# A change to a kernel

A Trainium2 kernel in raw Bass. Each change is traced through the code before it is run; then its result is given, and at the end why.

## The inputs

From the reference program:

~~~python
kernel_name = 'mk_gps_d1_gnn_r8_c30f04'
~~~

The reference program's inputs, by name, type and shape:

~~~text
x: float32 [1250, 512]
src: int32 [20000]
dst: int32 [20000]
L0_gnn_eps: float32 []
L0_gnn_W1: float32 [512, 1024]
L0_gnn_b1: float32 [1024]
L0_gnn_g1: float32 [1024]
L0_gnn_be1: float32 [1024]
L0_gnn_W2: float32 [1024, 512]
L0_gnn_b2: float32 [512]
L0_gnn_g2: float32 [512]
L0_gnn_be2: float32 [512]
L0_mix_Wq: float32 [512, 512]
L0_mix_bq: float32 [512]
L0_mix_Wk: float32 [512, 512]
L0_mix_bk: float32 [512]
L0_mix_Wv: float32 [512, 512]
L0_mix_bv: float32 [512]
L0_mix_Wp: float32 [512, 512]
L0_mix_bp: float32 [512]
L0_ffn_hash_proj: float32 [4, 512, 64]
L0_ffn_W1: float32 [64, 512, 256]
L0_ffn_W2: float32 [64, 256, 512]
~~~

## The kernel

This version passes the check below. Parts that the changes do not touch are left out, as marked.

~~~python
import concourse.bass as bass
from concourse import mybir
from contextlib import ExitStack
import math
F32 = mybir.dt.float32
I32 = mybir.dt.int32
U32 = mybir.dt.uint32
BF16 = mybir.dt.bfloat16
F16 = mybir.dt.float16
F32R = mybir.dt.float32r
ALU = mybir.AluOpType
ACT = mybir.ActivationFunctionType
AX = mybir.AxisListType
N = 1250
NT = 10
D = 512
HID = 1024
NE = 20000
ET = 157
WIN = 28
WMAX, KSLOT = 44, 960
OHG = 4
SPREAD = 15
BATCH = [(0, 1), (1, 3), (3, 6), (6, 10)]
ROOTS = 2
NEWTON = 14
NX, NY = 5, 4
CH = [(0, 418), (418, 416), (834, 416)]
NEXP = 64
CAP = 156
FILL = 13
def rows(i):
    return min(128, N - 128 * i)
def window(t, m):
    a, b = 128 * t, min(128 * (t + m), NE)
    sigma = math.sqrt(128 * m) * N * max(a + b, 256) / (NE * NE)
    return 2 * math.ceil((N * (b * b - a * a) / (NE * NE) + 2 + 6 * sigma) / 2)
# ... lines 38 to 50 left out
GRP = edge_groups()
NG = len(GRP)
def front_schedule():
    due = []
    def at(t, *step):
        due.append((t, len(due), step))
# ... lines 57 to 134 left out
LATE = 3
GROUPS = [(0, 4), (4, 8), (8, NT)]
XAT_AFTER = [[], [0], [1, 2], [3]]
ARGMAX = [(0, 3), (3, 5), (5, 7), (7, 9), (9, NT)]
def route_order():
    order = [("lgp", i) for i in range(4)]
    for i in range(NT):
        order += [("lgp", i)] if i >= 4 else []
        order += [("lgt", i), ("lgc", i)]
        order += [("am", q) for q, (_, e) in enumerate(ARGMAX) if e == i + 1]
    for i in range(NT):
        order += [("rt", i), ("xac", i)]
    return order + [("pick",)]
def bank_plan(order):
    filled, plan = [0] * 8, {}
    def fill(key, *banks):
        for b in banks:
            filled[b] += 1
        plan[key] = [(b, filled[b]) for b in banks]
# ... lines 154 to 194 left out
    for key in keys:
        fill(key, nb % 8)
        nb += 1
    for key in ("below0", "below1", "slots", "most"):
        fill(key, nb % 8)
        nb += 1
# ... lines 201 to 206 left out
def expert_order():
    order = [("tr", 0), ("up", 0), ("tr", 1), ("up", 1), ("hid", 0), ("tr", 2), ("down", 0), ("hid", 1)]
    for r in range(2, 32):
        order += [("tr", r + 1)] if r + 1 < 32 else []
        order += [("up", r), ("down", r - 1), ("hid", r)]
    return order + [("down", 31)]
def eviction_order():
    order = expert_order()
    for r in range(32 - LATE, 31):
        order.remove(("down", r))
        order.insert(order.index(("hid", r + 1)) + 1, ("down", r))
    return order
def gnn_mix_moe(nc, x_in, edg_in, chk_in, wcol_in, low_in, w1g, w2g, wqkvp, hp_in, vec_in, brow_in, cst_in, we_in, out):
    xn_d = nc.dram_tensor("xn_rows", [N, D], F32, kind="Internal").ap()
    xx_d = nc.dram_tensor("xx_rows", [N, D], F32, kind="Internal").ap()
    y_d = nc.dram_tensor("y_rows", [2 * N, D], F32, kind="Internal").ap()
    with ExitStack() as ctx:
        def sb(name, shape, dt=F32):
            return ctx.enter_context(nc.sbuf_tensor(name, shape, dt))
        def sem(name):
            return ctx.enter_context(nc.semaphore("s_" + name))
        mm, transpose = nc.tensor.matmul, nc.tensor.transpose
        V, A, G = nc.vector, nc.scalar, nc.gpsimd
        SPLIT, END = 20240, 44204
        cuts = [0, 5000, 10000, SPLIT, 27896, 32896, 36992, END]
        with ExitStack() as names:
            ROUND = [names.enter_context(nc.sbuf_tensor(f"ROUND_{q}", [128, cuts[q + 1] - cuts[q]], F32R))
# ... lines 234 to 236 left out
        def big(first, size):
            return BIG1[:, first:first + size] if first < SPLIT else BIG2[:, first - SPLIT:first - SPLIT + size]
        def rounded(first, size):
            q = max(k for k in range(len(ROUND)) if cuts[k] <= first)
            return ROUND[q][:, first - cuts[q]:first - cuts[q] + size]
        def by(ap, k):
            return ap.rearrange("p (k n) -> p k n", k=k)
        XA = sb("XA", [128, NT, D])
        CST = sb("CST", [128, 743])
        VEC = sb("VEC", [128, 45])
        XG4 = sb("XG4", [128, D])
        KSUM = sb("KSUM", [128, D])
        KVB = sb("KVB", [128, 4, 128])
        KSB = sb("KSB", [128, 4, 128])
        EXTRA = sb("EXTRA", [128, 4096])
        KS32 = by(EXTRA[:, 2048:2176], 4)
        EDG = by(EXTRA[:, 2176:2176 + 2 * ET].bitcast(I32), 2)
        LOROW = sb("LOROW", [1, NG], I32)
        FLAG = sb("FLAG", [1, 4])
        FLAGI = sb("FLAGI", [1, 4], I32)
        EST = sb("EST", [128, 4])
        DC = sb("DC", [128, 2])
        IC = sb("IC", [128, 2], I32)
        ST = sb("ST", [128, NT, 6])
        MV = sb("MV", [128, NT, 2])
        RR = sb("RR", [128, NT])
        NM = sb("NM", [128, NT])
        RP1 = sb("RP1", [128, NT])
        BST = sb("BST", [128, 2, 3, 6])
        BMV = sb("BMV", [128, 2, 8])
        NEG1 = sb("NEG1", [128, 1])
        BQ1 = sb("BQ1", [128, 4])
        OPE = sb("OPE", [128, 1])
        EPS = sb("EPS", [128, 1])
        TRIB = sb("TRIB", [128, 128], BF16)
        ONEB = sb("ONEB", [128, 128], BF16)
        TIDX = sb("TIDX", [128, 32], I32)
        SCIDX = sb("SCIDX", [128, 32], I32)
        PS = ctx.enter_context(nc.psum_tensor("PS", [128, 8, 512], F32))
        IDN = CST[:, 0:128]
        TRI = CST[:, 128:256]
        IOTA = CST[:, 256:544]
        BD = CST[:, 544:672]
        VAL = CST[:, 672:682]
        AID = CST[:, 682:702]
        ONE = CST[:, 742:743]
# ... lines 283 to 286 left out
        XT, HTL, HTH = by(big(XT0, 5000), 4), by(rounded(XT0, 5000), 4), by(rounded(XT0 + 5000, 5000), 4)
        HTHf = HTH.bitcast(F32)
        XN, XNL, XNH = by(big(XN0, 5120), NT), by(rounded(XN0, 5120), NT), by(rounded(XN0 + 5120, 5120), NT)
        XNHf, XNLf = XNH.bitcast(F32), XNL.bitcast(F32)
        AT16 = by(big(AT0, 6250).bitcast(F16), NT)
        ATR = [rounded(AT0 + 6400 + 418 * s, 418) for s in range(3)]
        QT = by(big(QT0, 5000), 4)
        QZL, QZH = by(rounded(QT0, 5000), 4), by(rounded(RW0, 5000), 4)
        QZHf = QZH.bitcast(F32)
        GTS = by(big(KK0, 2048), 4)
        TMP = by(big(TM0, 2048), 4)
        WV = by(big(TM0, 2048), 4)
        WK, WQ = by(big(RW0, 2048), 4), by(big(RW0 + 2048, 2048), 4)
        PHI = [TMP[:, 0, :], TMP[:, 2, :], big(KK0, 512), big(KK0 + 512, 512)]
        BK, BP = big(BR0, 512), KSB[:, :, :].rearrange("p r e -> p (r e)")
        KEYOH = by(big(XT0 + 5000, OHG * KSLOT // 2).bitcast(F16), OHG)
        SRCOH = big(XT0 + 7240, OHG * 256).bitcast(F16).rearrange("p (g m w) -> p g m w", g=OHG, m=4)
        KEYF, SMF, NSM = (big(XT0 + 8264 + ET * q, ET) for q in range(3))
        IOTA16 = big(XT0 + 5000 + OHG * KSLOT // 2, NT * WMAX // 2).bitcast(F16)
        DIF = by(big(XT0 + 8884, 512).bitcast(F16), 8)
        WP = by(big(OH0, 2048), 4)
        CHK, WCOL = by(big(QT0 + 4100, 2 * ET).bitcast(I32), 2), big(QT0 + 4100 + 3 * ET, ET)
        NWV = by(big(QT0 + 4900, 16), 4)
        SELB = big(XT0 + 9868, 128)
        KBI, REL, ORD = (big(XT0 + 9396 + ET * q, ET) for q in range(3))
        FRWi = big(QT0 + 4100 + 2 * ET, ET)[0:1, :].bitcast(I32)
        ZR = [XG4[:, 0:418], KVB[:, :, :].rearrange("p r e -> p (r e)")[:, 0:418], XG4[:, 0:418]]
        ML, MH = by(rounded(AT0, 2048), 4), by(rounded(AT0 + 2048, 2048), 4)
# ... lines 315 to 325 left out
        HPX = by(big(XT0 + 5000, 1028), 4)
        HP = HPX[:, :, 0:256]
        ZERO = KVB[:, :, :].rearrange("p r e -> p (r e)")
        XNF = XN
        GXW = big(TM0, 512)
        OHW = big(TM0 + 512, 256)
        IOTAW = IOTA[:, 0:250]
        TM2 = by(big(41088, 2048), 4)
        RB = big(43136, 1024)
        RT = big(XT0, 4608)
        LG = big(41232, 2560).rearrange("p (a e) -> p a e", a=4 * NT)
        WIN1, WIN2 = (big(43792 + 160 * q, 160).rearrange("p (i a b) -> p i a b", i=NT, a=4) for q in range(2))
        IOTB, REV = big(44112, 32).bitcast(BF16), big(44144, 32).bitcast(BF16)
        AHL = big(44176, 20).bitcast(BF16)
        AHI, ALO = AHL[:, 0:20], AHL[:, 20:40]
        S1 = big(18316, 1924)
        off = [0]
        def scr(n):
            off[0] += n
            return S1[:, off[0] - n:off[0]]
        IOTAQ = scr(64).bitcast(F16)
        BEFORE = scr(16).rearrange("p (a b) -> p a b", a=4)
        SAME = scr(20)
        MX, IR, RANK = scr(40), scr(40), scr(40)
        PICK = scr(80).rearrange("p (i k h) -> p i k h", i=NT, k=2)
        REST = scr(20)
        SEL = scr(10).bitcast(BF16)
        SELI, ODDI = scr(20).bitcast(I32), scr(20).bitcast(I32)
        ODD, SIGN, BASE, PAIR = scr(20), scr(20), scr(20), scr(20)
        RAW, POSf, QS = scr(20), scr(20), scr(20)
        NM2, RSTD, VHX, SQX = scr(NT), scr(32), scr(32), scr(32)
        BSX = scr(12).rearrange("p (j a) -> p j a", j=2)
        MVX = scr(4).rearrange("p (j a) -> p j a", j=2)
        SHX, NWT = scr(2).bitcast(I32), scr(2)
        FIRST = scr(1)
        QP = scr(10).bitcast(F16)
        OHS = scr(320).bitcast(BF16).rearrange("p (i e) -> p i e", i=NT)
        EQB = scr(768).bitcast(BF16).rearrange("p (a e) -> p a e", e=NEXP)
        OHE = RT[:, 0:640].bitcast(BF16).rearrange("p (i k e) -> p i k e", i=NT, k=2)
        PRD = RT[:, 640:1920].rearrange("p (i k e) -> p i k e", i=NT, k=2)
        LQ = RT[:, 1920:3200].bitcast(BF16).rearrange("p (a q) -> p a q", a=20)
        RP, RPH, RPL = (RT[:, 3200 + 320 * q:3520 + 320 * q].bitcast(BF16).rearrange("p (a r) -> p a r", a=20)
                        for q in range(3))
        VIDX = RT[:, 4200:4264].rearrange("p (a r) -> p a r", a=2)
        XG = [TM2[:, 0, :], TM2[:, 1, :], TM2[:, 2, :], XG4[:, :], big(4608, D)]
        HG = S1[:, 900:1412].rearrange("p (s d) -> p s d", s=2)
        SQUARE = S1[:, 1412:1924]
        HT = TM2[:, 3, :].rearrange("p (s d) -> p s d", s=2)
        XTT = [a[:, :, :].rearrange("p r e -> p (r e)") for a in (KSB, KVB)]
        YS = [RB[:, 0:512], RB[:, 512:1024], KSUM[:, :], big(4096, D)]
        YL = big(20240, 10240).rearrange("p (i a d) -> p i a d", i=NT, a=2)
        HOT = by(rounded(KK0, 1250 * LATE), LATE)
        YHI, YLO = (by(rounded(36992 + 512 * LATE * q, 512 * LATE), LATE) for q in range(2))
        LTK, LTQ = big(32800, LATE), by(big(32800 + LATE, 5 * LATE), LATE)
# ... lines 380 to 385 left out
        PARTED = [(big(5120, 768), 0), (big(32528, 256), 768), (XA[:, 8:10, :].rearrange("p i d -> p (i d)"), 1024)]
        NR = len(ring) + 1
        NPR = (NR + 1) // 2
        SPLIT_W = range(NR, NR + 6)
        def weights(e, first, size):
            if e % NR < NR - 1:
                return ring[e % NR][:, first:first + size]
            part, begin = [p for p in PARTED if p[1] <= first][-1]
            return part[:, first - begin:first - begin + size]
        def loads(e):
            return 2 if e in SPLIT_W else len(PARTED) if e % NR == NR - 1 else 1
        def landed(r):
            return 16 * sum(loads(e) for q in range(r % NPR, r + 1, NPR) for e in (2 * q, 2 * q + 1))
# ... lines 399 to 401 left out
        def at_of(key):
            return plan[key][0]
# ... lines 404 to 415 left out
        (s_pool, s_key, s_dif, s_oh, s_soa, s_sod, s_koh, s_st, s_sq, s_rr, s_xn, s_xh, s_xl, s_res0, s_ke,
         s_phi, s_ksum, s_g, s_ope, s_qe, s_q, s_atr, s_agg, s_hth, s_htl, s_qz, s_qzl,
         s_kvt, s_mh) = (
            sem(n) for n in ("pool", "key", "dif", "oh", "soa", "sod", "koh", "st", "sq", "rr", "xn", "xh", "xl", "res0",
                             "ke", "phi", "ksum", "g", "ope", "qe", "q", "atr",
                             "agg", "hth", "htl", "qz", "qzl", "kvt", "mh"))
        s_hot, s_xz, s_nwt = sem("hot"), sem("xz"), sem("nwt")
        (s_link, s_w1h, s_w1s, s_w2s, s_nv, s_ns, s_nb, s_relu, s_h1h, s_h1s, s_xst, s_rstd, s_nm, s_sel, s_par, s_lgz, s_ohs, s_lq,
         s_tidx, s_res, s_most) = (
            sem(n) for n in ("link", "w1h", "w1s", "w2s", "nv", "ns", "nb", "relu", "h1h", "h1s", "xst", "rstd", "nm", "sel",
                             "par", "lgz", "ohs", "lq", "tidx", "res", "most"))
        fu = {n: sem("fu_" + n) for n in
              ("load", "idx", "w", "row", "xt", "xc", "up", "gelu", "down", "yc", "sc", "xg", "ys", "hid", "dve", "tab", "end", "nrm", "fin", "drop", "dy")}
        ra = {n: sem("ra_" + n) for n in ("one", "sum", "end", "x", "t", "u", "s")}
        ra.update({n: fu[n] for n in ("idx", "row", "dve")})
        M2 = CAP - 64
        EX = big(20240, 2048)
# ... lines 433 to 438 left out
        XRAW = big(26660, D)[0:M2, :]
        DROP, DIDX = big(27172, 20), big(27192, 20).bitcast(I32)
        IT, IS = big(26640, 1)[0:M2, :].bitcast(I32), big(26641, 1)[0:M2, :].bitcast(I32)
        DSTC, SRCC = EDG[:, 1, :], EDG[:, 0, :]
        NKEY = {"key": 1, "bad": 2, "flag": 3}
        TILES = [0] + [t + m for t, m, _ in GRP]
        SRC_ON_ACT = [g % 3 != 0 for g in range(NG)]
        def stored(sems, last, n):
            return [(sems[q % n], 16 * (q // n + 1)) for q in range(max(0, last - n + 1), last + 1)]
        LAST = [(31 - LATE - q) // NY + 1 for q in range(NY)]
        def conv_free(j):
            if j % NT == NT - 1:
                b, use = plan["agg", j // NT][3]
                return full[b], use
            return s_agg, (j // NT) * (NT - 1) + j % NT + 1
        def end_of_experts(eng):
            b, use = at_of(("down", 31))
            eng.wait_ge(full[b], use)
            for sm, value in stored(sd_ys, 31 - LATE, NY):
                eng.wait_ge(sm, value)
        def tensor(pe):
            def products(o, ah, al, bh, bl, first, last):
                mm(o, ah, bh, start=first, stop=False)
                mm(o, ah, bl, start=False, stop=False)
                return mm(o, al, bh, start=False, stop=last)
            def bank(key):
                b, use = at_of(key)
                if use > 1:
                    pe.wait_ge(moved[b], use - 1)
                return b, use
            for step in order:
# ... lines 470 to 591 left out
                elif kind == "wide":
                    pe.wait_ge(s_key, NKEY["flag"])
                    far = pe.value_load(FLAGI[0:1, 0:1], min_val=0, max_val=2000)
                    with pe.If(far >= WIN):
                        wide_pe(pe)
                elif kind == "m":
# ... lines 598 to 625 left out
            def rows_of_x(f):
                pe.wait_ge(s_res0, NT)
                for g, (a, e) in enumerate(GROUPS):
                    b, use = bank(("xat", f, g))
                    for i in range(a, e):
                        ins = transpose(PS[:, b, 128 * (i - a):128 * (i - a) + rows(i)], XA[0:rows(i), i, 128 * f:128 * f + 128],
                                        IDN[0:rows(i), 0:rows(i)])
                    ins.then_inc(full[b], 1)
# ... lines 634 to 685 left out
            def idle(b, n):
                for q in range(n):
                    mm(PS[:, b, 0:257], HPX[:, 0, 0:128], HPX[:, 1, :], start=True, stop=True)
# ... lines 689 to 709 left out
            ins.then_inc(full[b], 1)
            b, use = at_of("most")
            pe.wait_ge(moved[b], use - 1)
            pe.wait_ge(s_most, 1)
# ... lines 714 to 716 left out
            for q in range(FILL):
                mm(PS[:, b, 0:512], TRIB[:, :], OHS[:, 0:8, :], start=True, stop=True)
            for step in ro:
                kind, r, (b, use) = step[0], step[1], at_of(step)
                s = r % 2
                pe.wait_ge(moved[b], use - 1)
                if kind == "tr":
                    pe.wait_ge(sd_xg[r % NX], 16 * (r // NX + 1))
                    for k in range(4):
                        ins = transpose(PS[:, b, 128 * k:128 * k + 128], XG[r % NX][:, 128 * k:128 * k + 128], IDN)
                elif kind == "up":
                    bt, ut = at_of(("tr", r))
                    pe.wait_ge(moved[bt], ut)
                    if r == 31:
                        pe.wait_ge(sd_half, 32)
                    else:
                        pe.wait_ge(sd_we[r % NPR], landed(r))
                    for k in range(4):
                        for j in range(2):
                            ins = mm(PS[64 * j:64 * j + 64, b, 0:256], XTT[s][:, 128 * k + 64 * j:128 * k + 64 * j + 64],
                                     weights(2 * r + j, 256 * k, 256), start=(k == 0), stop=(k == 3))
                elif kind == "hid":
                    bu, uu = at_of(("up", r))
                    pe.wait_ge(moved[bu], uu)
                    for f2 in range(2):
                        ins = transpose(PS[:, b, 128 * f2:128 * f2 + 128], HG[:, s, 128 * f2:128 * f2 + 128], IDN)
                else:
                    bh, uh = at_of(("hid", r))
                    pe.wait_ge(moved[bh], uh)
                    if r == 31:
                        pe.wait_ge(sd_we[r % NPR], landed(r))
                    for f2 in range(2):
                        for j in range(2):
                            ins = mm(PS[64 * j:64 * j + 64, b, :], HT[:, s, 128 * f2 + 64 * j:128 * f2 + 64 * j + 64],
                                     weights(2 * r + j, 1024 + 512 * f2, 512), start=(f2 == 0), stop=(f2 == 1))
                ins.then_inc(full[b], 1)
            pe.wait_ge(s_res, 1)
            most = pe.value_load(FLAGI[0:1, 1:2], min_val=0, max_val=2 * N)
            with pe.If(most >= 64):
                end_of_experts(pe)
                full_pe(pe)
            for i in range(NT + 1):
                for j, ts in ((i, range(LATE - 1)), (i - 1, range(LATE - 1, LATE))):
                    if 0 <= j < NT:
                        n, (b, use) = rows(j), at_of(("fin", j))
                        for t in ts:
                            if t == 0 and j < 8:
                                pe.wait_ge(moved[b], use - 1)
                            elif t == 0:
                                pe.wait_ge(s_res, 1 + j - 8 + 1)
                            if j == 0:
                                pe.wait_ge(s_hot, t + 1)
                                bd, ud = at_of(("down", 32 - LATE + t))
                                pe.wait_ge(moved[bd], ud)
                            mm(PS[0:n, b, :], HOT[:, t, 128 * j:128 * j + n], YHI[:, t, :], start=(t == 0), stop=False)
                            ins = mm(PS[0:n, b, :], HOT[:, t, 128 * j:128 * j + n], YLO[:, t, :], start=False,
                                     stop=(t == LATE - 1))
                        if j < i:
                            ins.then_inc(full[b], 1)
        def vector(dve):
            done = [0]
            def link(ins):
                done[0] += 1
                ins.then_inc(s_link, 1)
                dve.wait_ge(s_link, done[0])
            KBIi, SMIi = KBI.bitcast(I32), ORD.bitcast(I32)
            dve.wait_ge(sd_cst, 16)
            V.tensor_copy(IOTA16[:, 0:288], IOTA)
            V.tensor_scalar(IOTA16[:, 288:NT * WMAX], IOTA[:, 0:NT * WMAX - 288], 288.0, None, ALU.add).then_inc(s_oh, 1)
            dve.wait_ge(s_pool, 1)
            for step in order:
                kind = step[0]
                if kind == "prep" and step[1] == 0:
                    dve.wait_ge(sd_edg, 48)
                    V.tensor_scalar(KBIi, SRCC, 7, None, ALU.arith_shift_right)
                    V.tensor_tensor(REL, DSTC, CHK[:, 1, :], ALU.subtract)
                    link(V.tensor_scalar(SMIi, SRCC, 127, None, ALU.bitwise_and))
# ... lines 794 to 950 left out
                elif kind == "widev":
                    dve.wait_ge(s_key, NKEY["flag"])
                    dve.wait_ge(s_htl, 12)
                    far = dve.value_load(FLAGI[0:1, 0:1], min_val=0, max_val=2000)
                    with dve.If(far >= WIN):
                        wide_dve(dve)
                elif kind == "ml":
# ... lines 958 to 969 left out
            def residual(i):
                n, (b, use) = rows(i), at_of(("p", i))
                dve.wait_ge(moved[b], use)
                V.scalar_tensor_tensor(XA[0:n, i, :], XA[0:n, i, :], NM[0:n, i:i + 1], BP[0:n, :], ALU.add,
                                       ALU.add).then_inc(s_res0, 1)
# ... lines 975 to 1005 left out
            def add_x(f):
                for g, (a, e) in enumerate(GROUPS):
                    o, w = 128 * a, min(128 * e, N) - 128 * a
                    b, use = at_of(("xat", f, g))
                    dve.wait_ge(full[b], use)
                    dve.wait_ge(s_relu, 9 + f if f < 3 else 12 + g)
                    V.tensor_tensor(H2[:, f, o:o + w], H2[:, f, o:o + w], PS[:, b, 0:w], ALU.add).then_inc(moved[b], 1)
# ... lines 1013 to 1106 left out
            V.tensor_scalar(TIDX[:, :], SCIDX[:, :], 1, None, ALU.arith_shift_right).then_inc(s_tidx, 1)
            b, use = at_of("most")
            dve.wait_ge(full[b], use)
            V.tensor_reduce(FLAG[0:1, 1:2], PS[0:1, b, 0:128], AX.X, ALU.max).then_inc(moved[b], 1)
# ... lines 1111 to 1121 left out
                    ins = V.scalar_tensor_tensor(y, NWT, 1.5, y, ALU.subtract, ALU.mult)
                    if q < 2:
                        link(ins)
                ins.then_inc(s_rstd, 1)
            root(0)
            for step in eviction_order():
                kind, r, (b, use) = step[0], step[1], at_of(step)
                if kind == "hid":
                    dve.wait_ge(full[b], use)
                    if r >= 2:
                        bd, ud = at_of(("down", r - 2))
                        dve.wait_ge(full[bd], ud)
                    V.tensor_copy(HT[:, r % 2, :], PS[:, b, 0:256]).then_inc(moved[b], 1)
                    if r % 2 == 1 and r // 2 + 1 < 16:
                        root(r // 2 + 1)
                elif kind == "down":
                    dve.wait_ge(full[b], use)
                    t = r - (32 - LATE)
                    if r >= NY:
                        dve.wait_ge(sd_ys[r % NY], 16 * min(r // NY, LAST[r % NY]))
                    if t >= 0:
                        link(V.tensor_tensor(YS[r % NY], PS[:, b, :], XG[r % NX], ALU.add))
                        link(V.tensor_scalar(YHI[:, t, :], YS[r % NY], 0.5, None, ALU.mult))
                        V.scalar_tensor_tensor(YLO[:, t, :], YS[r % NY], 0.5, YHI.bitcast(F32)[:, t, :], ALU.mult,
                                               ALU.subtract).then_inc(moved[b], 1)
                    else:
                        V.tensor_tensor(YS[r % NY], PS[:, b, :], XG[r % NX], ALU.add).then_inc(moved[b], 1)
                    if r == 31 - 2 * LATE:
                        link(V.tensor_copy(LTK, TIDX[:, 32 - LATE:32]))
                        link(V.scalar_tensor_tensor(LTQ, IOTA[:, 0:5].unsqueeze(1).broadcast_to([128, LATE, 5]), -250.0,
                                                    LTK.unsqueeze(2).broadcast_to([128, LATE, 5]), ALU.mult, ALU.add))
                    if 32 - 2 * LATE <= r < 32 - LATE:
                        t = r - (32 - 2 * LATE)
                        V.tensor_tensor(HOT[:, t, :].rearrange("p (q w) -> p q w", q=5),
                                        IOTA[:, 0:250].unsqueeze(1).broadcast_to([128, 5, 250]),
                                        LTQ[:, t, :].unsqueeze(2).broadcast_to([128, 5, 250]), ALU.is_equal).then_inc(s_hot, 1)
            dve.wait_ge(s_res, 1)
            most = dve.value_load(FLAGI[0:1, 1:2], min_val=0, max_val=2 * N)
            with dve.If(most >= 64):
                end_of_experts(dve)
                full_dve(dve)
            dve.wait_ge(s_nm, NT)
            link(V.tensor_scalar(NM2, NM[:, :], -2.0, None, ALU.mult))
            for i in range(NT + 1):
                if i < NT:
                    n = rows(i)
                    dve.wait_ge(sd_row[i], 32)
                    done[0] += 1
                    V.scalar_tensor_tensor(YL[0:n, i, 0, :], YL[0:n, i, 0, :], NM2[0:n, i:i + 1], YL[0:n, i, 1, :], ALU.add,
                                           ALU.add).then_inc(s_link, 1)
                if i > 0:
                    n, (b, use) = rows(i - 1), at_of(("fin", i - 1))
                    y = YL[0:n, i - 1, 0, :]
                    dve.wait_ge(full[b], use)
                    dve.wait_ge(s_link, done[0] - (1 if i < NT else 0))
                    V.scalar_tensor_tensor(y, y, 0.5, PS[0:n, b, :], ALU.mult, ALU.add).then_inc(s_res, 1)
        def scalar(act):
            act.dma_start(CST[:, :], cst_in[:, 0:743]).then_inc(sd_cst, 16)
            act.dma_start(WK, wqkvp[0].rearrange("(k p) n -> p k n", p=128)).then_inc(sd_w["k"], 16)
            act.dma_start(VEC[:, :], vec_in[:, :]).then_inc(sd_vec, 16)
            act.dma_start(BK, brow_in[:, 0:512]).then_inc(sd_brow, 16)
            act.dma_start(BP, brow_in[:, 512:1024]).then_inc(sd_brow, 16)
            act.dma_start(SELB, cst_in[:, 743:871]).then_inc(sd_brow, 16)
            act.dma_start(WQ, wqkvp[2].rearrange("(k p) n -> p k n", p=128)).then_inc(sd_w["q"], 16)
            act.dma_start(WP, wqkvp[3].rearrange("(k p) n -> p k n", p=128)).then_inc(sd_w["p"], 16)
            for step in order:
                kind = step[0]
                if kind == "sq":
                    q = slice(*BATCH[step[1]])
                    act.wait_ge(s_st, BATCH[step[1]][1])
                    if step[1] == 0:
                        act.wait_ge(s_pool, 2)
                    A.activation(RR[:, q], MV[:, q, 1], ACT.Sqrt, bias=EPS[:, 0:1]).then_inc(s_sq, 1)
                elif kind == "xn":
                    i, n = step[1], rows(step[1])
                    act.wait_ge(s_rr, 1 + sum(i >= b for _, b in BATCH[:-1]))
                    A.activation(XN[0:n, i, :], XA[0:n, i, :], ACT.Identity, bias=NM[0:n, i:i + 1],
# ... lines 1199 to 1281 left out
            def norm(t, m, buf):
                act.wait_ge(s_nv, t + 1)
                A.activation(m[:, 3:4], m[:, 2:3], ACT.Sqrt).then_inc(s_ns, 1)
                act.wait_ge(s_nb, t + 1)
                for a, e in GROUPS if t == 11 else [(0, NT)]:
                    part = buf[:, 128 * a:min(128 * e, N)]
                    A.activation(part, part, ACT.Relu, bias=m[:, 7:8], scale=m[:, 5:6]).then_inc(s_relu, 1)
# ... lines 1289 to 1314 left out
                    A.copy(NM[0:n, i:i + 1], PS[0:n, b, 256:257]).then_inc(s_nm, 1)
                    A.copy(LG[0:n, 4 * i:4 * i + 4, :].rearrange("p h e -> p (h e)"), PS[0:n, b, 0:256]).then_inc(moved[b], 1)
                elif kind == "xac":
                    i, n, (b, use) = step[1], rows(step[1]), at_of(("rt", step[1]))
                    act.wait_ge(full[b], use)
                    act.wait_ge(s_nm, NT)
                    A.activation(XA[0:n, i, :], PS[0:n, b, :], ACT.Identity, bias=NM[0:n, i:i + 1]).then_inc(moved[b], 1)
                    act.wait_ge(moved[b], use)
                    act.dma_start(xx_d[128 * i:128 * i + n, :], XA[0:n, i, :]).then_inc(sd_xx[i // 4], 16)
            A.activation(FIRST, EPS[:, 0:1], ACT.Gelu)
            def squares(r):
                act.wait_ge(sd_xg[r % NX], 16 * (r // NX + 1))
                if r:
                    act.wait_ge(s_xst, r)
                A.activation(SQUARE, XG[r % NX], ACT.Square, accum_out=SQX[:, r:r + 1]).then_inc(s_xst, 1)
            for step in [ro[0], ro[2], ro[1], *ro[3:]]:
                kind, r, (b, use) = step[0], step[1], at_of(step)
                s = r % 2
                if kind == "tr":
                    act.wait_ge(full[b], use)
                    if r >= 2:
                        bu, uu = at_of(("up", r - 2))
                        act.wait_ge(full[bu], uu)
                    A.copy(XTT[s][:, :], PS[:, b, :]).then_inc(moved[b], 1)
                    if r == 0:
                        squares(0)
                        squares(1)
                elif kind == "up":
                    act.wait_ge(full[b], use)
                    if r >= 2:
                        bh, uh = at_of(("hid", r - 2))
                        act.wait_ge(full[bh], uh)
                    act.wait_ge(s_rstd, r // 2 + 1)
                    A.activation(HG[:, s, :], PS[:, b, 0:256], ACT.Gelu, scale=RSTD[:, r:r + 1]).then_inc(moved[b], 1)
                    if r + 2 < 32:
                        squares(r + 2)
            act.wait_ge(s_res, 1)
            most = act.value_load(FLAGI[0:1, 1:2], min_val=0, max_val=2 * N)
            with act.If(most >= 64):
                end_of_experts(act)
                full_act(act)
            for i in range(NT):
                n = rows(i)
                act.wait_ge(s_res, 1 + i + 1)
                act.dma_start(out[128 * i:128 * i + n, :], YL[0:n, i, 0, :]).then_inc(sd_out, 16)
            for g, (i, e) in enumerate(GROUPS):
                act.wait_ge(sd_xx[g], 16 * (e - i))
            act.wait_ge(sd_yz, 16 * 20)
            act.wait_ge(sd_out, 16 * NT)
        def gpsimd(pool):
            G.memset(MV[:, :, :], 1.0).then_inc(s_pool, 1)
            G.memset(big(AT0, 6250), 0.0)
            G.memset(NEG1[:, :], -1.0)
            G.memset(NWV[:, 2, :], 1.5)
            G.memset(EPS[:, :], 1e-5).then_inc(s_pool, 1)
            G.memset(ONEB[:, :], 1.0).then_inc(s_pool, 1)
            G.memset(KVB[:, 0, :], 1.0).then_inc(s_pool, 1)
            for step in order:
                kind = step[0]
                if kind == "phi":
                    i, n = step[1], rows(step[1])
                    u = PHI[i % 4][0:n, :]
                    pool.wait_ge(s_phi, i + 1)
                    if i == 0:
                        G.tensor_copy(KSUM[:, :], u).then_inc(s_ksum, 1)
                    else:
                        pool.wait_ge(s_ksum, i)
                        G.tensor_tensor(KSUM[0:n, :], KSUM[0:n, :], u, ALU.add).then_inc(s_ksum, 1)
                elif kind == "nwt":
                    q, w = slice(*BATCH[step[1]]), BATCH[step[1]][1] - BATCH[step[1]][0]
                    v, t, half, y = NWV[:, 0, 0:w], NWV[:, 1, 0:w], NWV[:, 2, 0:w], RR[:, q]
                    done = NEWTON * (step[1] - ROOTS)
                    def newton(ins):
                        nonlocal done
                        done += 1
                        ins.then_inc(s_nwt, 1)
                        pool.wait_ge(s_nwt, done)
                    pool.wait_ge(s_st, BATCH[step[1]][1])
                    newton(G.tensor_scalar(v, MV[:, q, 1], 0.5, 0.5e-5, ALU.mult, ALU.add))
                    newton(G.tensor_scalar(y.bitcast(I32), v.bitcast(I32), -0.5, float(0x5f3759df - 2 ** 22), ALU.mult, ALU.add))
# ... lines 1395 to 1399 left out
                elif kind == "wide":
                    pool.wait_ge(s_key, NKEY["flag"])
                    far = pool.value_load(FLAGI[0:1, 0:1], min_val=0, max_val=2000)
                    with pool.If(far >= WIN):
                        wide_pool(pool)
            b, use = at_of(("m", 3))
            pool.wait_ge(full[b], use)
            G.memset(ZERO, 0.0).then_inc(s_pool, 1)
            G.memset(XG4[:, 128:512], 0.0)
            G.memset(XG4[:, 0:128], 1.0 / D).then_inc(s_pool, 1)
            b, use = at_of(("h1", 7, 2))
            pool.wait_ge(full[b], use)
            G.memset(HPX[:, :, 256:257], -1.0 / D).then_inc(s_pool, 1)
            def gather_pair(r):
                G.indirect_dma_start(out=XG[r % NX], out_offset=None, in_=xx_d[:, :],
                                     in_offset=bass.IndirectOffsetOnAxis(ap=TIDX[:, r:r + 1], axis=0),
                                     bounds_check=N - 1, oob_is_err=False).then_inc(sd_xg[r % NX], 16)
            def scatter_pair(r):
                b, use = at_of(("down", r))
                pool.wait_ge(moved[b], use)
                G.indirect_dma_start(out=y_d[:, :], out_offset=bass.IndirectOffsetOnAxis(ap=SCIDX[:, r:r + 1], axis=0),
                                     in_=YS[r % NY], in_offset=None, bounds_check=2 * N - 1,
                                     oob_is_err=False).then_inc(sd_ys[r % NY], 16)
            step = [0]
            def chain(ins):
                step[0] += 1
                ins.then_inc(s_par, 1)
                pool.wait_ge(s_par, step[0])
            pool.wait_ge(s_sel, 4)
            chain(G.tensor_copy(ODD, ODDI))
            chain(G.tensor_scalar(SIGN, ODD, -2.0, 1.0, ALU.mult, ALU.add))
            chain(G.tensor_tensor(BASE, SAME, SIGN, ALU.mult))
            chain(G.tensor_tensor(BASE, BASE, ODD, ALU.subtract))
            pool.wait_ge(s_sel, 5)
            chain(G.tensor_tensor(RPH, RP, AHI.unsqueeze(2).broadcast_to([128, 20, 32]), ALU.mult))
            chain(G.tensor_tensor(RPL, RP, ALO.unsqueeze(2).broadcast_to([128, 20, 32]), ALU.mult))
            pool.wait_ge(s_tidx, 1)
            for g, (i, e) in enumerate(GROUPS):
                pool.wait_ge(sd_xx[g], 16 * (e - i))
            b, use = at_of("slots")
            pool.wait_ge(full[b], use)
            for r in range(NX):
                gather_pair(r)
            b, use = at_of("slots")
            pool.wait_ge(moved[b], use)
            pool.wait_ge(sd_yz, 16 * 20)
            for r in range(32):
                if r + NX < 32:
                    b, use = at_of(("down", r))
                    pool.wait_ge(moved[b], use)
                    late = r + NX - (32 - LATE)
                    if late >= 0:
                        G.memset(XG[r % NX], 0.0).then_inc(s_xz, 1)
                        pool.wait_ge(s_xz, late + 1)
                    gather_pair(r + NX)
                if r != 1 and r - 1 <= 31 - LATE:
                    scatter_pair(max(r - 1, 0))
            pool.wait_ge(s_res, 1)
            most = pool.value_load(FLAGI[0:1, 1:2], min_val=0, max_val=2 * N)
            with pool.If(most >= 64):
                end_of_experts(pool)
                full_pool(pool)
        def sync(sp):
            def load_expert(e):
                if e % NR < NR - 1:
                    sp.dma_start(ring[e % NR], we_in[e]).then_inc(sd_we[e // 2 % NPR], 16)
                else:
                    for part, begin in PARTED:
                        sp.dma_start(part, we_in[e][:, begin:begin + part.shape[1]]).then_inc(sd_we[e // 2 % NPR], 16)
            def load_half(e, h):
                landing = sd_half if e >= 62 and h == 0 else sd_we[e // 2 % NPR]
                sp.dma_start(weights(e, 1024 * h, 1024), we_in[e][:, 1024 * h:1024 * h + 1024]).then_inc(landing, 16)
            sp.dma_start(EDG[:, :, :], edg_in.rearrange("p (a t) -> p a t", a=2)).then_inc(sd_edg, 16)
            sp.dma_start(WCOL, wcol_in[:, :]).then_inc(sd_edg, 16)
            sp.dma_start(CHK[:, 0:2, :], chk_in.rearrange("p (a t) -> p a t", a=2)).then_inc(sd_edg, 16)
            for i in range(NT):
                n = rows(i)
                sp.dma_start(XA[0:n, i, :], x_in[128 * i:128 * i + n, :]).then_inc(sd_row[i], 16)
                if i == 2:
                    sp.dma_start(LOROW[:, :], low_in[:, 0:NG]).then_inc(sd_edg, 16)
                    sp.dma_start(FRWi, low_in[:, NG:NG + ET]).then_inc(sd_edg, 16)
            sp.wait_ge(s_q, 12)
            sp.dma_start(WV, wqkvp[1].rearrange("(k p) n -> p k n", p=128)).then_inc(sd_w["v"], 16)
            sp.wait_ge(s_key, NKEY["flag"])
            for b, use in plan["agg", 2]:
                sp.wait_ge(full[b], use)
            far = sp.value_load(FLAGI[0:1, 0:1], min_val=0, max_val=2000)
            with sp.If(far >= WIN):
                wide_sp(sp)
            sp.dma_start(big(XN0, 4096), w1g[:, :]).then_inc(sd_w1, 16)
            b, use = at_of(("kvt",))
            sp.wait_ge(full[b], use)
            for t in range(4):
                if t == 2:
                    for e in (20, 21):
                        load_expert(e)
                    b, use = at_of(("p", NT - 1))
                    sp.wait_ge(full[b], use)
# ... lines 1498 to 1510 left out
                load_expert(4 + t)
            for e in range(8, 16):
                load_expert(e)
            for q in range(2):
                sp.wait_ge(sd_xx[q], 64)
                load_expert(16 + q)
            sp.wait_ge(sd_xg[0], 16)
            for e in (18, 19, 22):
                if e == 22:
                    sp.wait_ge(sd_xx[2], 32)
                load_expert(e)
            for e in range(NR, 61, 2):
                pair = (e - NR) // 2
                if e in SPLIT_W:
                    b, use = at_of(("up", pair))
                    sp.wait_ge(full[b], use)
                    load_half(e, 0)
                    load_half(e + 1, 0)
                b, use = at_of(("down", pair))
                sp.wait_ge(full[b], use)
                if e in SPLIT_W:
                    load_half(e, 1)
                    load_half(e + 1, 1)
                else:
                    load_expert(e)
                    load_expert(e + 1)
            b, use = at_of(("down", (61 - NR) // 2))
            sp.wait_ge(full[b], use)
            load_expert(61)
            load_half(62, 0)
            b, use = at_of(("down", (63 - NR) // 2))
            sp.wait_ge(full[b], use)
            load_half(63, 0)
            for h in range(1, 2):
                for e in range(62, 64):
                    load_half(e, h)
            sp.wait_ge(s_res, 1)
            most = sp.value_load(FLAGI[0:1, 1:2], min_val=0, max_val=2 * N)
            with sp.If(most >= 64):
                end_of_experts(sp)
                full_sp(sp)
            for sm, value in stored(sd_ys, 31 - LATE, NY):
                sp.wait_ge(sm, value)
            for i in range(NT):
                n = rows(i)
                sp.dma_start(YL[0:n, i, :, :], yv[128 * i:128 * i + n, :, :]).then_inc(sd_row[i], 16)
        def wide_dve(eng):
            n = [0]
            def link(ins):
                n[0] += 1
                ins.then_inc(ra["dve"], 1)
                eng.wait_ge(ra["dve"], n[0])
            for i in range(NT):
                m = rows(i)
                V.tensor_tensor(XNF[0:m, i, :], XNLf[0:m, i, :], XNHf[0:m, i, :], ALU.add).then_inc(ra["x"], 1)
            for i in range(NT):
                m = rows(i)
                pv = PS[:, 4 + i % 2, :].rearrange("p (k n) -> p k n", k=4)[:, :, 0:m]
                eng.wait_ge(ra["t"], i + 1)
                V.tensor_scalar(XT[:, :, 128 * i:128 * i + m], pv, OPE[:, 0:1], None, ALU.mult).then_inc(ra["u"], 1)
            eng.wait_ge(ra["u"], NT)
            with eng.Fori(0, ET) as i:
                n[0] = 0
                link(V.tensor_copy(DC[:, 0:1], DSTC[:, bass.ds(i, 1)]))
                V.tensor_copy(IC[:, 0:1], SRCC[:, bass.ds(i, 1)]).then_inc(ra["idx"], 1)
                for q in range(5):
                    V.tensor_scalar(OHW[:, 0:250], IOTAW, DC[:, 0:1], None, ALU.is_equal).then_inc(ra["one"], 1)
                    link(V.tensor_scalar(DC[:, 0:1], DC[:, 0:1], -250.0, None, ALU.add))
                    eng.wait_ge(ra["sum"], q + 1)
                    if q == 4:
                        eng.sem_clear(ra["sum"])
                    win = XT[:, :, 250 * q:250 * q + 250].rearrange("p (b f) w -> p b f w", b=2)
                    add = PS[:, 4:6, 0:500].rearrange("p b (f w) -> p b f w", f=2)
                    link(V.tensor_tensor(win, add, win, ALU.add))
                eng.sem_clear(ra["dve"])
            n[0] = 0
            link(V.tensor_copy(HTH, XT))
            V.tensor_tensor(HTL, XT, HTHf, ALU.subtract).then_inc(ra["end"], 1)
            eng.sem_clear(ra["dve"])
        def wide_sp(eng):
            for i in range(NT):
                m = rows(i)
                eng.wait_ge(ra["x"], i + 1)
                eng.dma_start(xn_d[128 * i:128 * i + m, :], XNF[0:m, i, :]).then_inc(ra["s"], 16)
            eng.wait_ge(ra["s"], 16 * NT)
            eng.wait_ge(ra["end"], 1)
        def wide_pool(eng):
            eng.wait_ge(ra["s"], 16 * NT)
            with eng.Fori(0, ET):
                eng.wait_ge(ra["idx"], 1)
                eng.sem_clear(ra["idx"])
                G.indirect_dma_start(out=GXW, out_offset=None, in_=xn_d[:, :],
                                     in_offset=bass.IndirectOffsetOnAxis(ap=IC[:, 0:1], axis=0)).then_inc(fu["xg"], 16)
                eng.drain().then_inc(ra["row"], 1)
        def wide_pe(eng):
# ... lines 1606 to 1613 left out
            eng.wait_ge(ra["u"], NT)
            with eng.Fori(0, ET):
                eng.wait_ge(ra["row"], 1)
                eng.sem_clear(ra["row"])
# ... lines 1618 to 1626 left out
        def take(eng, name, value):
            eng.wait_ge(fu[name], value)
            eng.sem_clear(fu[name])
        def full_dve(eng):
            n = [0]
            def link(ins):
                n[0] += 1
                ins.then_inc(fu["dve"], 1)
                eng.wait_ge(fu["dve"], n[0])
            link(V.tensor_scalar(DROP, POSf, CAP - 0.5, 8192.0, ALU.is_lt, ALU.mult))
            V.scalar_tensor_tensor(DIDX, AID, -1.0, DROP, ALU.add, ALU.add).then_inc(fu["drop"], 1)
            link(V.tensor_scalar(QS, POSf, -64.0, None, ALU.add))
            link(V.tensor_tensor(L2, IOTA[:, 0:M2].unsqueeze(1).broadcast_to([128, 20, M2]),
                                 QS.unsqueeze(2).broadcast_to([128, 20, M2]), ALU.is_equal))
            link(V.tensor_tensor(R2F, IOTA[:, 0:NEXP].unsqueeze(1).broadcast_to([128, 20, NEXP]),
                                 SEL.unsqueeze(2).broadcast_to([128, 20, NEXP]), ALU.is_equal))
            link(V.tensor_tensor(R2F, R2F, AID.unsqueeze(2).broadcast_to([128, 20, NEXP]), ALU.mult))
            V.memset(DC[:, 0:1], 0.0).then_inc(fu["tab"], 1)
            take(eng, "up", 1)
            link(V.tensor_copy(V2, PS[0:M2, 0, 0:NEXP]))
            link(V.tensor_scalar(V3, V2, 1.0, -1.0, ALU.max, ALU.add))
            link(V.tensor_copy(T2, V3))
            link(V.tensor_scalar(T2, T2, 1, None, ALU.arith_shift_right))
            link(V.tensor_scalar(V3, V2, 0.5, 8192.0, ALU.is_lt, ALU.mult))
            link(V.scalar_tensor_tensor(V3, V2, -1.0, V3, ALU.add, ALU.add))
            link(V.tensor_copy(S2, V3))
            eng.sem_clear(fu["dve"])
            with eng.Fori(0, NEXP) as e:
                n[0] = 0
                link(V.tensor_copy(IT, T2[:, bass.ds(e, 1)]))
                link(V.tensor_copy(IS, S2[:, bass.ds(e, 1)]))
                eng.sem_clear(fu["dve"])
                V.memset(DC[:, 0:1], 0.0).then_inc(fu["load"], 1)
                V.memset(DC[:, 1:2], 0.0).then_inc(fu["idx"], 1)
                take(eng, "row", 1)
                n[0] = 0
                link(V.bn_stats(BSX[0:M2, 0, :], XG[0][0:M2, :]))
                link(V.bn_aggr(MVX[0:M2, 0, :], BSX[0:M2, 0, :]))
                v, y, sh, t = VHX[0:M2, 0:1], RSTD[0:M2, 0:1], SHX[0:M2, 0:1], NWT[0:M2, 0:1]
                link(V.tensor_scalar(v, MVX[0:M2, 0, 1:2], 1e-5, 0.5, ALU.add, ALU.mult))
                link(V.tensor_scalar(sh, v.bitcast(I32), 1, None, ALU.arith_shift_right))
                link(V.tensor_scalar(y.bitcast(I32), sh, -1.0, float(0x5f3759df - 2 ** 22 - 2 ** 31), ALU.mult, ALU.add))
                for q in range(3):
                    link(V.tensor_tensor(t, y, y, ALU.mult))
                    link(V.tensor_tensor(t, t, v, ALU.mult))
                    link(V.scalar_tensor_tensor(y, t, 1.5, y, ALU.subtract, ALU.mult))
                link(V.tensor_copy(XRAW, XG[0][0:M2, :]))
                eng.sem_clear(fu["dve"])
                V.tensor_scalar(XG[0][0:M2, :], XG[0][0:M2, :], y, None, ALU.mult).then_inc(fu["nrm"], 1)
                take(eng, "xt", 1)
                V.tensor_copy(XTT[0][:, :].rearrange("p (k n) -> p k n", k=4)[:, :, 0:M2],
                              PS[:, 0, :].rearrange("p (k n) -> p k n", k=4)[:, :, 0:M2]).then_inc(fu["xc"], 1)
                take(eng, "down", 1)
                V.tensor_tensor(YS[0][0:M2, :], PS[0:M2, 4, :], XRAW, ALU.add).then_inc(fu["yc"], 1)
                take(eng, "sc", 1)
            V.memset(DC[:, 0:1], 0.0).then_inc(fu["fin"], 1)
            V.memset(DC[:, 1:2], 0.0).then_inc(fu["end"], 1)
        def full_pool(eng):
            eng.wait_ge(fu["drop"], 1)
            eng.wait_ge(sd_xal, 64)
            for q in range(20):
                n = rows(q // 2)
                if q >= 8:
                    eng.wait_ge(fu["dy"], 16 * (q - 7))
                G.indirect_dma_start(out=y_d[:, :], out_offset=bass.IndirectOffsetOnAxis(ap=DIDX[0:n, q:q + 1], axis=0),
                                     in_=XA[0:n, q // 2, :], in_offset=None, bounds_check=2 * N - 1,
                                     oob_is_err=False).then_inc(fu["dy"], 16)
            with eng.Fori(0, NEXP):
                take(eng, "idx", 1)
                G.indirect_dma_start(out=XG[0][0:M2, :], out_offset=None, in_=xx_d[:, :],
                                     in_offset=bass.IndirectOffsetOnAxis(ap=IT, axis=0)).then_inc(fu["xg"], 16)
                eng.drain().then_inc(fu["row"], 1)
                take(eng, "yc", 1)
                G.indirect_dma_start(out=y_d[:, :], out_offset=bass.IndirectOffsetOnAxis(ap=IS, axis=0),
                                     in_=YS[0][0:M2, :], in_offset=None, bounds_check=2 * N - 1,
                                     oob_is_err=False).then_inc(fu["ys"], 16)
                eng.drain().then_inc(fu["sc"], 1)
        def full_sp(eng):
            for q in range(2):
                eng.dma_start(XA[:, 4 * q:4 * q + 4, :],
                              xx_d[512 * q:512 * q + 512, :].rearrange("(i p) d -> p i d", p=128)).then_inc(sd_xal, 16)
            for i in (8, 9):
                eng.dma_start(XA[0:rows(i), i, :], xx_d[128 * i:128 * i + rows(i), :]).then_inc(sd_xal, 16)
            with eng.Fori(0, NEXP) as e:
                take(eng, "load", 1)
                eng.dma_start(EX[:, :], we_in[bass.ds(e, 1), :, :].rearrange("a p n -> (a p) n")).then_inc(fu["w"], 16)
            take(eng, "end", 1)
            eng.wait_ge(fu["dy"], 16 * 20)
        def full_act(eng):
            with eng.Fori(0, NEXP):
                take(eng, "gelu", 1)
                A.activation(HT[:, 0, 0:2 * M2], PS[:, 2, 0:2 * M2], ACT.Gelu).then_inc(fu["hid"], 1)
        def full_pe(eng):
            take(eng, "tab", 1)
            for j in range(20):
                last = mm(PS[0:M2, 0, 0:NEXP], L2[:, j, :], R2F[:, j, :], start=(j == 0), stop=(j == 19))
            last.then_inc(fu["up"], 1)
            with eng.Fori(0, NEXP):
                take(eng, "nrm", 1)
                for k in range(4):
                    last = nc.tensor.transpose(PS[:, 0, 128 * k:128 * k + M2], XG[0][0:M2, 128 * k:128 * k + 128],
                                               IDN[0:M2, 0:M2])
                last.then_inc(fu["xt"], 1)
                take(eng, "xc", 1)
                take(eng, "w", 16)
                for f2 in range(2):
                    for k in range(4):
                        last = mm(PS[:, 2, M2 * f2:M2 * f2 + M2], EX[:, 256 * k + 128 * f2:256 * k + 128 * f2 + 128],
                                  XTT[0][:, 128 * k:128 * k + M2], start=(k == 0), stop=(k == 3))
                last.then_inc(fu["gelu"], 1)
                take(eng, "hid", 1)
                for f2 in range(2):
                    last = mm(PS[0:M2, 4, :], HT[:, 0, M2 * f2:M2 * f2 + M2],
                              EX[:, 1024 + 512 * f2:1024 + 512 * f2 + 512], start=(f2 == 0), stop=(f2 == 1))
                last.then_inc(fu["down"], 1)
            eng.wait_ge(fu["fin"], 1)
# ... lines 1743 to 1765 left out
def kernel(**inputs):
# ... lines 1767 to 1771 left out
    def tiles(a):
        return a.reshape(ET, 128).T
# ... lines 1774 to 1785 left out
    def cols(a):
        return a.reshape(-1, 128).T
# ... lines 1788 to 1805 left out
    for name, a in arrays.items():
        a = np.ascontiguousarray(a)
        ins[f"in_{name}"] = a
        args.append(nc.dram_tensor(f"in_{name}", a.shape, _mybir.dt.from_np(a.dtype), kind="ExternalInput").ap())
    out = nc.dram_tensor("out_0", (N, D), _mybir.dt.float32, kind="ExternalOutput").ap()
# ... lines 1811 to 1814 left out
~~~

## The check

Each version is built for the chip and then run in the instruction-level simulator with its race detector on. The run must end, and the outputs must be finite and agree with the reference within bounds. A version can fail by a data race, a semaphore race, a deadlock, NaN or inf, wrong values, a read of memory that it has not written, or a refusal by the build. The simulator fills memory that was never written with NaN and refuses most reads of bytes that still belong to an earlier tile. The race detector takes semaphore waits and drains, with what follows from them, as order. Queue order serves between TensorE's matmuls and transposes, except in the row-tile case below; on another engine it does not order a compute instruction's write after an earlier compute instruction's read, whatever the distance. It also counts as data races, when nothing orders them, two engines on one PSUM bank and 32-partition quadrant, reads included; two matmuls from different row tiles of one tiling mode into one bank and quadrant; and two Pool instructions in which different Q7 cores both read or both write the same 16 partitions, the cores being counted from each operand's start partition. A wait on an engine's compute instruction covers its earlier compute instructions. Most reads of SBUF or PSUM bytes last written under another tensor's name are refused, padding included.

## Change 1, to the kernel above

~~~diff
--- before.py
+++ after.py
@@ -752,7 +752,7 @@
                 ins.then_inc(full[b], 1)
             pe.wait_ge(s_res, 1)
             most = pe.value_load(FLAGI[0:1, 1:2], min_val=0, max_val=2 * N)
-            with pe.If(most >= 64):
+            with pe.If(most >= 1):
                 end_of_experts(pe)
                 full_pe(pe)
             for i in range(NT + 1):
@@ -1157,7 +1157,7 @@
                                         LTQ[:, t, :].unsqueeze(2).broadcast_to([128, 5, 250]), ALU.is_equal).then_inc(s_hot, 1)
             dve.wait_ge(s_res, 1)
             most = dve.value_load(FLAGI[0:1, 1:2], min_val=0, max_val=2 * N)
-            with dve.If(most >= 64):
+            with dve.If(most >= 1):
                 end_of_experts(dve)
                 full_dve(dve)
             dve.wait_ge(s_nm, NT)
@@ -1350,7 +1350,7 @@
                         squares(r + 2)
             act.wait_ge(s_res, 1)
             most = act.value_load(FLAGI[0:1, 1:2], min_val=0, max_val=2 * N)
-            with act.If(most >= 64):
+            with act.If(most >= 1):
                 end_of_experts(act)
                 full_act(act)
             for i in range(NT):
@@ -1456,7 +1456,7 @@
                     scatter_pair(max(r - 1, 0))
             pool.wait_ge(s_res, 1)
             most = pool.value_load(FLAGI[0:1, 1:2], min_val=0, max_val=2 * N)
-            with pool.If(most >= 64):
+            with pool.If(most >= 1):
                 end_of_experts(pool)
                 full_pool(pool)
         def sync(sp):
@@ -1546,7 +1546,7 @@
                     load_half(e, h)
             sp.wait_ge(s_res, 1)
             most = sp.value_load(FLAGI[0:1, 1:2], min_val=0, max_val=2 * N)
-            with sp.If(most >= 64):
+            with sp.If(most >= 1):
                 end_of_experts(sp)
                 full_sp(sp)
             for sm, value in stored(sd_ys, 31 - LATE, NY):
~~~

### Trace

1. Hunks in order: the PE, DVE, ACT, Pool and SP branches each change `most >= 64` to `most >= 1`. All five read the same `FLAGI[0:1, 1:2]` after `s_res >= 1`. No allocation, shape or instruction changes; only which branch executes.

2. Can engines disagree on the branch? All load one integer and compare with one constant. `FLAG[0:1, 1:2]` is a maximum over `PS[0:1, b, 0:128]`; its producing lines are partly left out. If it is the fullest expert's count, 2500 choices over 64 experts give at least 40, so all five enter. Below 1, all five skip and the old path stands.

3. Does the fallback add wrong rows with no expert above 64? `QS = POSf - 64` is compared with 0..91, so a position below 64 matches nothing and `V2` is 0. Then `T2 = (max(0,1)-1)>>1 = 0`, and `S2 = 0 - 1 + 8192 = 8191`. The gather takes row 0, and the scatter has `bounds_check=2 * N - 1` = 2499 with `oob_is_err=False`, so nothing lands. `DIDX` gets AID-1+8192 for every POSf below 155.5, also dropped. If some position exceeds 63, those rows are the ones the branch is meant to supply.

4. Entry order: might fallback writes hit live weights? `end_of_experts` waits `full` of ("down", 31) and the scatters up to pair 28. PE reaches down 31 after the `moved` waits on hid and up, so the ACT reads are covered. DVE evicted down 31 before its branch. `EX` spans 20240..22288; `HOT`, `YHI` (36992..38528) and `YLO` (to 40064) must survive. `XRAW` ends at 27172 and `DIDX` at 27212; `XG[0]` starts at 41088, `HT` at 42624, `YS[0]` at 43136. `KK0`, `L2` and `R2F` are in unprinted lines.

5. Scratch in S1: summing `scr` puts `SEL` at 320..330, `POSf` at 470..490, `RSTD` at 520..552 and `NWT` at 634..636. `HG` starts at 900, so the expert loop's writes to `HG` have not overwritten them.

6. Trip e=0: DVE links IT and IS, increments `load` and `idx`. SP clears `load` and fetches EX (`w` +16). Pool clears `idx`, gathers, drains, increments `row`. DVE clears `row`, runs links from n=0, clears `dve`, increments `nrm`. PE: `xt`; DVE: `xc`; PE takes `w`, then `gelu`; ACT: `hid`; PE: `down`; DVE: `yc`; Pool: scatter, drain, `sc`.

7. Trips e=31 and e=63: can a clear meet the next increment? `load` is raised again only after `sc`; SP's clear precedes its EX transfer, which precedes `w`, `down`, `yc`, `sc`. The clears of `idx`, `nrm`, `xt`, `gelu`, `hid`, `yc` sit in the same ring. Each take is met by a single producer. `xg` and `ys` reach 1024 with no waiter.

8. Does the drain cover the indirect DMA? Both `row` and `sc` rest on `eng.drain()`. The check counts drains as order; the Trainium skill says a drain waits for an engine to go idle, and does not say that this includes a queued DMA. This remains the main uncertainty.

9. Same-engine reuse on DVE: the read of `XRAW` in the YS add precedes the next write through `yc` and `sc`. XG[0]'s in-place scale follows the linked copy. `y` is reread only before `nrm`. The DC memsets are separated by ring waits.

10. PSUM: bank 0 is read for V2 before `nrm`, and for XTT before `xc`; bank 2 by ACT before `hid`; bank 4 by DVE before `yc`. PE leaves after `fin`, raised behind the last `sc`. Each start/stop group in bank 2 finishes before the next starts.

11. Numerics: the Newton seed is negative and three sign flips leave a positive root. Row 0 of `xx_d` is finite, so no NaN arises.

12. `dy`: twenty scatters, waits `16 * (q - 7)` with up to eight in flight on one semaphore. Could other increments meet that wait? DVE's `sd_edg >= 48` likewise stands beside two later `sd_edg` loads on one queue, yet that does not settle the Pool queue. No data use depends on the partial waits; SP waits the full 320.

13. XA reload: SP had waited all three `sd_xx` totals (64, 64, 32), and `sd_xal` sums to 4×16 = 64 as Pool expects.

14. Exit: SP takes `end` and the `dy` total before loading YL over EX and DIDX.

15. Forecast: the forced branch repeats a closed handshake and drops its rows. The riskiest access is the gathered `XG[0]`, closed by `eng.drain().then_inc(fu["row"], 1)`; residual risks are that drain and the `dy` waits. A pass is expected.

Verdict before the run: it passes the check (chance of passing: 77 in 100).

### Result

The version failed with a semaphore race.

~~~text
SemaphoreRace: Pool (I-742) waits for semaphore $239 s_fu_dy >= 16, which can be met by Pool (I-718) (incremented it to 16) and also by Pool (I-739) (incremented it to 128): on hardware the wait may pass after either.
~~~

## Trying a fix

Step 12 raised the `dy` waits but left the question open. With `pool.If(most >= 1)`, `full_pool` now runs. It issues scatters q = 0 to 7 without a wait, each adding 16 to `s_fu_dy`. At q = 8, `16 * (q - 7)` asks for 16, meant as scatter 0. Scatter 0 (I-718) takes the count to 16 and scatter 7 (I-739) to 128. Nothing orders scatter 7 after that wait (I-742) or after scatter 0: a DMA's packets may be spread over engines that have no mutual order. So any of them can fill the count. A repair can make each wait count every increment already issued. Waiting for whole batches of eight does this and keeps the limit of eight in flight and the one total of 320 that SP waits for.

~~~diff
--- before.py
+++ after.py
@@ -1687,6 +1687,6 @@
             for q in range(20):
                 n = rows(q // 2)
-                if q >= 8:
-                    eng.wait_ge(fu["dy"], 16 * (q - 7))
+                if q in (8, 16):
+                    eng.wait_ge(fu["dy"], 16 * q)
                 G.indirect_dma_start(out=y_d[:, :], out_offset=bass.IndirectOffsetOnAxis(ap=DIDX[0:n, q:q + 1], axis=0),
                                      in_=XA[0:n, q // 2, :], in_offset=None, bounds_check=2 * N - 1,
~~~

The waits become 128 before scatter 8 and 256 before scatter 16. Each equals the sum of all increments issued by then, and every later scatter is ordered after the wait. SP's 320 still counts all twenty, and at most eight are in flight. The remaining risk is a fault hidden behind this one: the expert loop was never reached on Pool, and `row` and `sc` rest on drains after indirect DMAs. The left-out views `L2` and `R2F` are a smaller risk. Chance of passing: 70 in 100.

The patched version passed the check.

The run confirms that waits for 128 and 256 clear the report, and that neither the expert loop's two drains nor the unprinted `L2` and `R2F` hid a second fault on these inputs; the patched version was not run on a chip. The patch cures the fault and keeps all five branches. It gives up an overlap: scatter 8 now waits for all eight earlier scatters, though no printed access needs that order. Counting every increment issued on the one shared semaphore is not the only repair: a semaphore for each of the eight slots would let scatter 8 wait for scatter 0 alone (not run).

## Why change 1 failed

The rule comes from the check and the settled order of DMAs: an increment that a wait did not count is safe when it is ordered after the wait, or after the increments that the wait counted. The later scatters of the first eight are neither.

Before the change the branch stood behind `most >= 64`. The kernel passed with the same waits in it, which points to a branch that was not taken on the check's inputs.

On a chip the ambiguity is real: the Trainium skill's DMA page says two DMAs in flight on one semaphore can fill the count with early engine completions. No printed access depends on a partial wait, so a wrong result is not expected there (not run).

The trace in hindsight. Step 12 is the wrong one. It quoted `16 * (q - 7)`, saw "up to eight in flight on one semaphore", asked whether other increments could meet the wait, and then closed on "No data use depends on the partial waits". That answers a data race, not a semaphore race, which the check names separately. The comparison with `sd_edg >= 48` showed nothing about Pool's queue. The Trainium skill's DMA page asks for one semaphore per in-flight slot, which should have decided the question.

Step 15 listed "the `dy` waits" as a leftover risk behind the drain, yet forecast a pass. Step 8's drain doubt was not borne out in the check: the patched version keeps both drains and passes. Step 7's "`xg` and `ys` reach 1024", 64 × 16, holds.

To carry over. When a change makes a dormant branch run, check each semaphore wait in it: if an increment that the wait does not count can help meet it in place of one that it counts, being ordered neither after the wait nor after the increments that it counts, it is a semaphore race even when no data depends on the wait.
